# A change to a kernel

A Trainium2 kernel in raw Bass. Each change is traced through the code before it is run; then its result is given, and at the end why.

## The inputs

From the reference program:

~~~python
kernel_name = 'mk_flamingo_gated_d2_seqx_r4_598e35'
~~~

The reference program's inputs, by name, type and shape:

~~~text
x: float32 [8, 112, 256]
ctx_1024: float32 [8, 375, 256]
g_xattn: float32 [2]
g_ffn: float32 [2]
L0_ffn_w1: float32 [1024, 256]
L0_ffn_conv_w: float32 [1024, 1, 3]
L0_ffn_conv_b: float32 [1024]
L0_ffn_w2: float32 [256, 1024]
L1_xattn_Wq: float32 [256, 256]
L1_xattn_bq: float32 [256]
L1_xattn_Wk: float32 [256, 256]
L1_xattn_bk: float32 [256]
L1_xattn_Wv: float32 [256, 256]
L1_xattn_bv: float32 [256]
L1_xattn_Wo: float32 [256, 256]
L1_xattn_bo: float32 [256]
L1_ffn_input_patterns: float32 [2048, 256]
L1_ffn_process_input_weights: float32 [1024, 2048]
L1_ffn_process_values: float32 [1024, 128]
L1_ffn_output_input_weights: float32 [2048, 128]
L1_ffn_output_patterns: float32 [2048, 256]
~~~

## The kernel

This version passes the check below. Parts that the changes do not touch are left out, as marked.

~~~python
import numpy as np
import concourse.bass as bass
from concourse import mybir
from contextlib import ExitStack
F32, BF16, I32 = mybir.dt.float32, mybir.dt.bfloat16, mybir.dt.int32
ALU = mybir.AluOpType
ACT = mybir.ActivationFunctionType
AX = mybir.AxisListType
B, S, D, SC = 8, 112, 256, 375
DH = D // 128
KB, RB = 16, 24
CT = 4
T = S + KB - 1
HID, HT = 1024, 8
NH, HD = 16, 16
KC, KCH = 125, 3
K_PARTS = (0, 1, 0, 1, 0, 2)
Q_PARTS = (0, 0, 1, 1, 2, 0)
SR = HD * len(K_PARTS)
LAG = 5
VW = NH * (HD + 1) + 15
NI, NP, NO, DPV = 2048, 1024, 2048, 128
NIT, NPT, NOT = NI // 128, NP // 128, NO // 128
BIG = 1.0e30
MAGIC = 12582912.0
TOK = B * S
SIGNALLED_BY_RESULT = ("expand", "ffn_down", "wo", "pattern", "output", "spread")
class Group:
    def __init__(self, name, banks, nth, nth_drain, before):
        self.name, self.banks, self.nth, self.nth_drain, self.before = name, banks, nth, nth_drain, before
class PsumPlan:
    def __init__(self, nbanks):
        self.uses = [0] * nbanks
        self.drains = [0] * nbanks
        self.last = [None] * nbanks
        self.groups = {}
    def add(self, name, *banks):
        before = []
        for b in banks:
            if self.last[b] is not None and self.last[b] not in before:
                before.append(self.last[b])
        self.uses[banks[0]] += 1
        if (name if isinstance(name, str) else name[0]) not in SIGNALLED_BY_RESULT:
            self.drains[banks[0]] += 1
        g = Group(name, banks, self.uses[banks[0]], self.drains[banks[0]], before)
        for b in banks:
            self.last[b] = g
        self.groups[name] = g
    def __getitem__(self, name):
        return self.groups[name]
def plan_psum():
    p = PsumPlan(8)
    n = [0]
    def ring(name, banks=tuple(range(8))):
        p.add(name, banks[n[0] % len(banks)])
        n[0] += 1
    for h in range(DH):
        for half in range(2):
# ... lines 59 to 89 left out
    for half in range(2):
        ring(("sxbc", half))
    for c in range(HT):
        for half in range(2):
            ring(("ffn_up", c, half))
    for half in range(2):
        ring(("hmaxT", half))
    for half in range(2):
# ... lines 98 to 101 left out
        for half in range(2):
            ring(("lnT2", h, half))
    for half in range(2):
        for t in range(2):
            ring(("qT", t, half))
    for f in range(-LAG - 1, 4 * B + 4):
        if 0 <= f + LAG + 1 < 4 * B:
            p.add(("qstack", f + LAG + 1), 3)
        if 0 <= f + LAG < 4 * B:
            for i in range(4):
                p.add(("smax", f + LAG, i), (4 * (f + LAG) + i) % 3)
        if 0 <= f < 4 * B:
            for c in range(KCH):
                p.add(("scoreT", f, c), 4 + (KCH * f + c) % 2)
            if f % 4 == 1:
                p.add(("pv", f // 4), 6)
        if f >= 4 and f % 4 >= 1:
            p.add((("pvT", "oT", "wo")[f % 4 - 1], f // 4 - 1), 7)
        if 0 <= f + 1 < 4 * B:
            p.add(("negT", f + 1), 7)
    n[0] = 0
    for h in range(DH):
        for half in range(2):
            ring(("lnT3", h, half))
    for m in range(NIT // 2):
        ring(("patT", m))
    for i in range(NIT):
        for half in range(2):
            ring(("pattern", i, half))
    for m in range(NOT // 4):
        ring(("oiwT", m))
    n[0] = 0
    for p_ in range(NPT):
        for m in range(NIT // 4):
            ring(("piwT", p_, m), (0, 1, 2, 3))
    for k in range(3):
        p.add(("actT", k), 7)
        for r in range(16):
            p.add(("count", k, r), 4 + r % 2)
        p.add(("ties", k), 6)
# ... lines 142 to 156 left out
def build_program(nc, x_in, ctx_in, g_xattn, g_ffn, w1_in, conv_w, conv_b, w2_in,
# ... lines 158 to 161 left out
    with ctx:
        class Region:
            def __init__(self, start):
                self.at = start
            def take(self, name, shape, dt=F32):
                size = int(np.prod(shape[1:])) * (2 if dt == BF16 else 4)
                h = nc.alloc_sbuf_tensor_at(name, list(shape), dt, offset=self.at)
                self.at += (size + 31) // 32 * 32
                return h
        top = (nc.sbuf_base + 63) // 64 * 64
        ra = Region(top)
        ident = ra.take("ident", [128, 128])
# ... lines 174 to 189 left out
        eps = ra.take("eps", [128, 1])
# ... lines 191 to 193 left out
        bn6 = ra.take("bn6", [S, B, 6])
        mv = ra.take("mv", [S, B, 2])
        sd = ra.take("sd", [S, B])
        rstd = ra.take("rstd", [S, B])
# ... lines 198 to 215 left out
        actscr = ra.take("actscr", [128, D])
        rw = Region(ra.at)
        w1T = rw.take("w1T", [128, DH, HID], BF16)
        w2T = rw.take("w2T", [128, HT, D], BF16)
        wqP = rw.take("wqP", [128, DH, D])
        wkP = rw.take("wkP", [128, DH, D])
        wvT = rw.take("wvT", [128, DH, D])
        woT = rw.take("woT", [128, DH, D])
        piw = Region(ra.at).take("piw", [128, 2, NI])
        rk = Region(rw.at)
        ks = rk.take("ks", [128, 3, NH, SC], BF16)
        kx = rk.take("kx", [128, 2, SC])
        kp = rk.take("kp", [128, 2, 3, SC], BF16)
        v1 = rk.take("v1", [KC, KCH, B, VW])
        rn = Region(rw.at)
        wnat = rn.take("wnat", [128, 4, 2, D])
        w1n = rn.take("w1n", [128, 2048])
        w2n = rn.take("w2n", [128, 2048])
        tern = [rn.take(f"tern{i}", [128, 2048], BF16) for i in range(2)]
        ln0 = rn.take("ln0", [S, B, D])
        ln0T = rn.take("ln0T", [128, DH, TOK])
        rl = Region(rw.at)
        piwT = rl.take("piwT", [128, NIT, NP])
        ln3 = rl.take("ln3", [S, B, D])
        c0 = max(rk.at, rl.at)
        rc = Region(c0)
        ctxP = rc.take("ctxP", [128, CT, B, D])
        rz = Region(c0)
        LG = rz.take("LG", [128, T, 50], BF16)
        UU = rz.take("UU", [128, T, 50], BF16)
        PR = rz.take("PR", [128, T + 1, 50], BF16)
        rx = Region(max(rc.at, rz.at))
        ctxT = Region(rx.at).take("ctxT", [128, DH, B, KB * RB])
        ctx2 = rx.take("ctx2", [128, CT, B, D])
        rd = Region(rx.at)
        dist = Region(rd.at).take("dist", [S, B, KB, RB])
        rp = Region(rd.at)
        dwave = rd.take("dwave", [128, T, RB])
        skewed = Region(max(rd.at, rx.at + 4 * B * KB * RB)).take("skewed", [T, B, KB, RB])
        rd.at = max(rd.at, rx.at + 4 * B * KB * RB)
        R = rd.take("R", [128, T + 1, RB + 1])
# ... lines 257 to 261 left out
        rf = Region(c0)
        hs = rf.take("hs", [128, HT, TOK])
        ln1 = rf.take("ln1", [S, B, D])
        qx = rf.take("qx", [S, B, D], BF16)
        qxT = rf.take("qxT", [128, DH, TOK], BF16)
        sxbc = rf.take("sxbc", [128, TOK])
        hb = rf.take("hb", [128, 2, B, S + 2])
        ct0 = rf.take("ct0", [128, 2, TOK])
        hmax = rf.take("hmax", [128, TOK])
        hmax2 = rf.take("hmax2", [128, TOK])
        s2bc = rf.take("s2bc", [128, TOK])
        q2 = rf.take("q2", [128, HT, TOK], BF16)
        rt = Region(c0)
        re_ = Region(rt.at)
        ln2 = rt.take("ln2", [S, B, D])
        ln2T = rt.take("ln2T", [128, DH, TOK])
        E = re_.take("E", [KC, 6, 4 * S])
        rt.at = max(rt.at, re_.at)
        qx32 = rt.take("qx32", [128, 2, TOK])
        qp = rt.take("qp", [128, 2, 3, TOK], BF16)
        qs = rt.take("qs", [128, 3, NH, S], BF16)
        negm = rt.take("negm", [S, NH])
        negp = rt.take("negp", [S, 2, NH, 3], BF16)
        pvs = rt.take("pvs", [128, 4 * S])
        rs = rt.take("rs", [S, NH])
        o = rt.take("o", [S, NH, HD])
        oT = rt.take("oT", [128, DH, S])
        loads = Region(max(rd.at, rf.at) - 4 * (NIT * D + NOT * DPV + NOT * D + NPT * DPV))
        assert rt.at <= loads.at
        r1 = Region(c0)
        ln3T = r1.take("ln3T", [128, DH, TOK])
        patT = r1.take("patT", [128, DH, NI])
        oiwT = r1.take("oiwT", [128, NO])
        gel = r1.take("gel", [128, 2, 448])
        acts = [r1.take(f"acts{k}", [128, B * n]) for k, n in enumerate((NIT, NPT, NOT))]
        aT = r1.take("aT", [128, 128])
        key = r1.take("key", [128, 128], I32)
        sgn = r1.take("sgn", [128, 128], I32)
        khi = r1.take("khi", [128, 128])
        klo = r1.take("klo", [128, 128])
        kval = r1.take("kval", [128, 128])
        picked = kval
        reach = r1.take("reach", [128, 3, 128], BF16)
        cand = r1.take("cand", [128, 3])
# ... lines 306 to 328 left out
        patn = loads.take("patn", [128, NIT, D])
# ... lines 330 to 333 left out
        ps = [ctx.enter_context(nc.psum_tensor(f"ps{i}", [128, 512], F32))[:, :] for i in range(8)]
        def sem(name):
            return ctx.enter_context(nc.semaphore(name))
        filled = [sem(f"filled{i}") for i in range(8)]
        drained = [sem(f"drained{i}") for i in range(8)]
        def fill(ins, name):
            ins.then_inc(filled[plan[name].banks[0]], 1)
        def drain(ins, name):
            ins.then_inc(drained[plan[name].banks[0]], 1)
        def wait_filled(eng, name):
            g = plan[name]
            eng.wait_ge(filled[g.banks[0]], g.nth)
        def wait_drained(eng, name):
            kind = name if isinstance(name, str) else name[0]
            if kind == "expand":
                eng.wait_ge(x_ready, name[1] + 1)
            elif kind == "ffn_down":
                eng.wait_ge(x_ready, B + name[1] + 1)
            elif kind == "wo":
                eng.wait_ge(x_ready, 2 * B + name[1] + 1)
            elif kind == "spread":
                eng.wait_ge(x_ready, 3 * B + name[1] + 1)
            elif kind == "pattern":
                eng.wait_ge(gel_ready, 2 * name[1] + name[2] + 1)
            elif kind == "output":
                eng.wait_ge(acts_ready, 3)
            else:
                g = plan[name]
                eng.wait_ge(drained[g.banks[0]], g.nth_drain)
        def claim(eng, name):
            for g in plan[name].before:
                wait_drained(eng, g.name)
        def bank(name):
            return ps[plan[name].banks[0]]
        def bankb(name):
            return ps[plan[name].banks[0]][:, :].bitcast(BF16)
        names = ("x", "ctx0", "ctx1", "ctx2", "ctx3", "again", "attnW", "ffnW", "small", "biasP", "pat", "oiw", "opat", "pval", "piw0", "piw1")
        loaded = {n: sem(f"loaded_{n}") for n in names}
        (consts_ready, stored, tg_ready, var_ready, sd_ready, ln_ready, bb_ready, aa_ready,
# ... lines 373 to 382 left out
        stack_loaded = [sem(f"stack_loaded{i}") for i in range(3)]
        def counter(eng, s):
            n = [0]
            def did(ins):
                n[0] += 1
                ins.then_inc(s, 1)
                return n[0]
            def settle(upto=None):
                eng.wait_ge(s, n[0] if upto is None else upto)
            return did, settle
        def wait_values(eng, step):
            if step % 4 == 3:
                wait_filled(eng, ("pv", step // 4))
            else:
                eng.wait_ge(pv_part, 3 * (step // 4) + step % 4 + 1)
        def cells(t, n):
            return t[:, 0:B * n].rearrange("p (b n) -> p b n", b=B)
        def hand(ap, dims):
            return bass.AP(ap.tensor, ap.offset, [list(ap.ap[0])] + dims)
        NCTX = (4, 4, 4, 5)
        block = ctx.enter_context(nc.Block())
        @block.sync
        def _(sp):
            sp.dma_start(x[:, :, :], x_in.rearrange("b s d -> s b d")).then_inc(loaded["x"], 16)
            def load_context(dst, sems):
                for kt in range(CT):
                    for g in range(4):
                        row = RB * (4 * kt + g)
                        n = min(32, SC - row)
                        sp.dma_start(dst[32 * g:32 * g + n, kt, :, :],
                                     ctx_in[:, row:row + n, :].rearrange("b r d -> r b d")).then_inc(sems[kt], 16)
                        if n < 32:
                            sp.dma_start(dst[32 * g + n:32 * g + 32, kt, :, :],
                                         ctx_in[:, 0:32 - n, :].rearrange("b r d -> r b d")).then_inc(sems[kt], 16)
# ... lines 417 to 441 left out
            def load_stack(b):
                for j, part in enumerate(K_PARTS):
                    sp.dma_start(ks[HD * j:HD * j + HD, b % 3, :, :],
                                 key_parts[b, part].rearrange("(n d) s -> d n s", d=HD)
                                 ).then_inc(stack_loaded[b % 3], 16)
            for i in range(2):
                sp.wait_ge(parts_stored[i], 16 * B)
            for b in range(3):
                load_stack(b)
            sp.wait_ge(x_ready, 2 * B)
            wait_filled(sp, ("scoreT", 3, KCH - 1))
            load_stack(3)
            sp.dma_start(patn[:, :, :], pat_in.rearrange("(c p) d -> p c d", p=128)).then_inc(loaded["pat"], 16)
            wait_filled(sp, ("scoreT", 7, KCH - 1))
            load_stack(4)
# ... lines 457 to 461 left out
            for b in range(6, B):
                wait_filled(sp, ("scoreT", 4 * b - 9, KCH - 1))
                load_stack(b)
            sp.wait_ge(x_ready, 3 * B)
            for i in range(NPT):
                if i >= 2:
                    wait_filled(sp, ("piwT", i - 2, NIT // 4 - 1))
                sp.dma_start(piw[:, i % 2, :], piw_in[128 * i:128 * (i + 1), :]).then_inc(loaded[f"piw{i % 2}"], 16)
            for b in range(B):
                sp.wait_ge(x_ready, 3 * B + b + 1)
                sp.dma_start(out[b], x[:, b, :]).then_inc(stored, 16)
            sp.wait_ge(stored, 16 * B)
        @block.gpsimd
        def _(pool):
# ... lines 476 to 518 left out
            for i, w in enumerate((w1n, w2n)):
# ... lines 520 to 522 left out
                settle()
                pool.tensor_scalar(tern[i][:, :], w[:, :], 1.0, -1.0, ALU.min, ALU.max).then_inc(tern_ready, 1)
            for u in range(2 * B):
                wait_drained(pool, ("kT", u // B, u % B))
# ... lines 527 to 532 left out
                settle()
                pool.tensor_tensor(part[:, 2, :], x32, part[:, 1, :], ALU.subtract).then_inc(k_split, 1)
            pool.wait_ge(k_split, 2 * B)
            wait_filled(pool, ("ternT", 1, 1))
            pool.memset(ks[SR:SR + 3, :, :, :], 1.0).then_inc(k_ones, 1)
        @block.vector
        def _(dve):
            did, settle = counter(dve, vec)
            tt, ts, stt = dve.tensor_tensor, dve.tensor_scalar, dve.scalar_tensor_tensor
            def layernorm(n, src, dst):
                for b in range(B):
                    if n:
                        dve.wait_ge(x_ready, (n - 1) * B + b + 1)
                    did(dve.bn_stats(bn6[:, b, :], src[:, b, :]))
                settle()
                for b in range(B):
                    last = dve.bn_aggr(mv[:, b, :], bn6[:, b, :])
                    if b < B - 1:
                        did(last)
                last.then_inc(var_ready, 1)
                dve.wait_ge(sd_ready, n + 1)
                did(dve.reciprocal(rstd[:, :], sd[:, :]))
                settle()
                for b in range(B):
                    ts(dst[:, b, :], src[:, b, :], mv[:, b, 0:1], rstd[:, b:b + 1],
                       ALU.subtract, ALU.mult).then_inc(ln_ready, 1)
            dve.wait_ge(loaded["x"], 16)
            layernorm(0, x, ln0)
# ... lines 561 to 601 left out
            def choices():
                last = 2 * (RB - 1)
                for t0 in range(0, T, 3):
                    n = min(3, T - t0)
                    cd, cl, cu = R[:, t0:t0 + n, 0:RB], R[:, t0:t0 + n, 1:RB + 1], R[:, t0 + 1:t0 + n + 1, 0:RB]
                    G = hand(LG[:, t0, last + 2:last + 3], [[50, n], [-2, RB]])
                    L = hand(LG[:, t0, last + 1:last + 2], [[50, n], [-2, RB]])
                    U = hand(UU[:, t0, last + 2:last + 3], [[50, n], [-2, RB]])
# ... lines 610 to 617 left out
            def choose(complete):
                if at[0] < len(todo) and todo[at[0]][0] <= complete:
                    if at[1] is not None:
                        settle(at[1])
                    at[1] = did(todo[at[0]][1]())
                    at[0] += 1
            for t in range(T):
# ... lines 625 to 634 left out
                if t == 40:
                    wait_filled(dve, "wsum")
                    drain(ts(wmean[:, :], bank("wsum")[:, 0:2], 1.0 / (HID * D), 1e-5, ALU.mult, ALU.max), "wsum")
                    wait_drained(dve, "wsum")
                    dve.reciprocal(winv[:, :], wmean[:, :]).then_inc(winv_ready, 1)
            while at[0] < len(todo):
                choose(T)
# ... lines 642 to 671 left out
            for b in range(B):
                nm = ("expand", b)
                wait_filled(dve, nm)
                stt(x[:, b, :], bank(nm)[0:S, 0:D], tg[0:S, 0:1], x[:, b, :], ALU.mult, ALU.add).then_inc(x_ready, 1)
            layernorm(1, x, ln1)
            dve.wait_ge(ln_ready, 2 * B)
            did(dve.tensor_reduce(am[:, :], ln1[:, :, :], AX.X, ALU.max, apply_absolute_value=True))
            settle()
# ... lines 680 to 689 left out
            for b in range(B):
                ts(qx[:, b, :], ln1[:, b, :], MAGIC, None, ALU.subtract).then_inc(qx_ready, 1)
            dve.wait_ge(loaded["small"], 96)
            did(ts(cws[:, :, :], cw[:, :, :], wmean[:, 0:1], None, ALU.mult))
# ... lines 694 to 754 left out
            for c in range(HT):
                did(tt(hs[:, c, :], hs[:, c, :], s2bc[:, :], ALU.mult))
                if c:
                    ts(q2[:, c - 1, :], hs[:, c - 1, :], MAGIC, MAGIC, ALU.add, ALU.subtract).then_inc(q2_ready, 1)
                settle()
            ts(q2[:, HT - 1, :], hs[:, HT - 1, :], MAGIC, MAGIC, ALU.add, ALU.subtract).then_inc(q2_ready, 1)
            for b in range(B):
                nm = ("ffn_down", b)
                wait_filled(dve, nm)
                stt(x[:, b, :], bank(nm)[0:S, 0:D], sx[:, b:b + 1], x[:, b, :], ALU.mult, ALU.add).then_inc(x_ready, 1)
            layernorm(2, x, ln2)
            for half in range(2):
                for t in range(2):
                    wait_drained(dve, ("qT", t, half))
                    cols = slice(448 * half, 448 * half + 448)
                    did(tt(qx32[:, t, cols], qx32[:, t, cols], qp[:, t, 0, cols], ALU.subtract))
                    settle()
                    did(dve.tensor_copy(qp[:, t, 1, cols], qx32[:, t, cols]))
                    settle()
                    tt(qp[:, t, 2, cols], qx32[:, t, cols], qp[:, t, 1, cols], ALU.subtract).then_inc(q_split, 1)
            for f in range(-LAG, 4 * B + 4):
                b, t = f // 4 - 1, f % 4
                u = f + LAG
                for i in range(4):
                    if u < 4 * B:
                        nm = ("smax", u, i)
                        wait_filled(dve, nm)
                        n = 4 * (u % 4) + i
                        drain(dve.tensor_reduce(negm[:, n:n + 1], bank(nm)[0:S, 0:SC], AX.X, ALU.max, negate=True), nm)
                    if i == 1 and b >= 0 and t == 1:
                        nm = ("pvT", b)
                        wait_filled(dve, nm)
                        pvt = bank(nm)[0:S, :].rearrange("p (h e) -> p h e", e=32)
                        did(dve.reciprocal(rs[:, :], pvt[:, :, HD]))
                        settle()
                        drain(tt(o[:, :, :], pvt[:, :, 0:HD], rs[:, :].unsqueeze(2).broadcast_to([S, NH, HD]),
                                 ALU.mult), nm)
                    if i == 1 and b >= 0 and t == 3:
                        nm = ("wo", b)
                        wait_filled(dve, nm)
                        stt(x[:, b, :], bank(nm)[0:S, 0:D], tg[0:S, 1:2], x[:, b, :],
                            ALU.mult, ALU.add).then_inc(x_ready, 1)
                    if i == 2 and 0 <= f + 1 < 4 * B:
                        nm = ("negT", f + 1)
                        wait_filled(dve, nm)
                        n = 4 * ((f + 1) % 4)
                        drain(dve.tensor_copy(qs[SR:SR + 3, (f + 1) // 4 % 3, n:n + 4, :].rearrange("p n s -> p (n s)"),
                                              bank(nm)[SR:SR + 3, 0:4 * S]), nm)
                if u < 4 * B and u % 4 == 3:
                    for i in range(3):
                        wait_drained(dve, ("smax", u, i + 1))
                    part = negp[:, u // 4 % 2, :, :]
                    did(dve.tensor_copy(part[:, :, 0], negm[:, :]))
                    settle()
                    did(tt(negm[:, :], negm[:, :], part[:, :, 0], ALU.subtract))
                    settle()
                    did(dve.tensor_copy(part[:, :, 1], negm[:, :]))
                    settle()
                    tt(part[:, :, 2], negm[:, :], part[:, :, 1], ALU.subtract).then_inc(neg_ready, 1)
                    dve.wait_ge(neg_ready, u // 4 + 1)
            layernorm(3, x, ln3)
            a0 = cells(acts[0], NIT)
            for i in range(NIT):
                for half in range(2):
                    dve.wait_ge(gel_ready, 2 * i + half + 1)
                    dve.tensor_reduce(a0[:, 4 * half:4 * half + 4, i],
                                      gel[:, half, :].rearrange("p (b s) -> p b s", b=4),
                                      AX.X, ALU.add).then_inc(gel_used, 1)
            dve.wait_ge(gel_used, 2 * NIT)
            ts(acts[0][:, :], acts[0][:, :], 1.0 / S, 0.0, ALU.mult, ALU.add).then_inc(acts_ready, 1)
            def largest(k, lanes, keep):
                nm = ("actT", k)
                wait_filled(dve, nm)
                drain(dve.tensor_copy(aT[0:lanes, :], bank(nm)[0:lanes, 0:128]), nm)
                wait_drained(dve, nm)
                bits = aT[0:lanes, :].bitcast(I32)
                v = {"key": key, "sgn": sgn, "low": eq, "khi": khi, "klo": klo, "kval": kval, "cand": cand,
# ... lines 832 to 911 left out
            dve.wait_ge(acts_ready, 2)
            dve.tensor_reduce(pmx[:, :], cells(acts[1], NPT), AX.X, ALU.max).then_inc(pmx_ready, 1)
            wait_filled(dve, "pmaxT")
            drain(dve.tensor_reduce(pm8[:, :], bank("pmaxT")[0:B, 0:128], AX.X, ALU.max), "pmaxT")
            wait_drained(dve, "pmaxT")
            ts(pmd[:, :], ident[0:B, 0:B], pm8[:, 0:1], None, ALU.mult).then_inc(pmd_ready, 1)
            wait_filled(dve, "pmaxb")
            drain(tt(cells(esel, NPT), cells(acts[1], NPT),
# ... lines 920 to 935 left out
            for b in range(B):
                nm = ("spread", b)
                wait_filled(dve, nm)
                stt(x[:, b, :], bank(nm)[0:S, 0:D], tg[0:S, 3:4], x[:, b, :], ALU.mult, ALU.add).then_inc(x_ready, 1)
        @block.scalar
        def _(act):
            did, settle = counter(act, scl)
            fn = act.activation
            def root(n):
                act.wait_ge(var_ready, n + 1)
                fn(sd[:, :], mv[:, :, 1], ACT.Sqrt, bias=eps[0:S, 0:1]).then_inc(sd_ready, 1)
            act.wait_ge(consts_ready, 1)
            root(0)
            for b in range(B):
                act.wait_ge(ln_ready, b + 1)
                settle()
                ins = fn(actscr[0:S, 0:D], ln0[:, b, :], ACT.Square, accum_out=bb[:, b:b + 1])
# ... lines 953 to 1005 left out
            for u in range(2 * B):
# ... lines 1007 to 1013 left out
                drain(fn(kp[:, u % 2, 0, :], bank(nm)[:, 0:SC], ACT.Identity, bias=bkP[:, t:t + 1]), nm)
            fn(bqs[:, :], bqP[:, :], ACT.Copy, scale=HD ** -0.5).then_inc(scl, 1)
            for b in range(B):
                nm = ("path", b)
# ... lines 1018 to 1024 left out
            for c in range(HT + 1):
                if c < HT:
# ... lines 1027 to 1030 left out
                    fn(ct0[:, c % 2, :].rearrange("p (b s) -> p b s", b=B), hb[:, c % 2, :, 1:S + 1], ACT.Identity,
                       bias=cb[:, c:c + 1], scale=cws[:, c, 1:2]).then_inc(ct0_ready, 1)
                if c >= 1:
                    act.wait_ge(conv_done, c)
                    fn(hs[:, c - 1, :], ct0[:, (c - 1) % 2, :], ACT.Silu).then_inc(silu_done, 1)
            root(2)
            for h in range(DH):
                for half in range(2):
                    nm = ("lnT2", h, half)
                    wait_filled(act, nm)
                    drain(fn(ln2T[:, h, 448 * half:448 * half + 448], bank(nm)[:, 0:448], ACT.Copy), nm)
            for half in range(2):
                for t in range(2):
                    nm = ("qT", t, half)
                    wait_filled(act, nm)
                    cols = slice(448 * half, 448 * half + 448)
                    did(fn(qx32[:, t, cols], bank(nm)[:, 0:448], ACT.Identity, bias=bqs[:, t:t + 1], scale=HD ** -0.5))
                    drain(fn(qp[:, t, 0, cols], bank(nm)[:, 0:448], ACT.Identity, bias=bqs[:, t:t + 1],
                             scale=HD ** -0.5), nm)
            for f in range(-LAG - 1, 4 * B + 4):
                b, t = f // 4 - 1, f % 4
                u = f + LAG + 1
                for c in range(KCH):
                    if c == 1 and b >= 0 and t == 2:
                        nm = ("oT", b)
                        wait_filled(act, nm)
                        drain(fn(oT[:, :, :].rearrange("p h s -> p (h s)"), bank(nm)[:, 0:DH * S], ACT.Copy), nm)
                    if c == 2 and u < 4 * B:
                        nm = ("qstack", u)
                        wait_filled(act, nm)
                        n = 4 * (u % 4)
                        drain(fn(qs[0:SR, u // 4 % 3, n:n + 4, :].rearrange("p n s -> p (n s)"),
                                 bank(nm)[0:SR, 0:4 * S], ACT.Copy), nm)
                    if 0 <= f < 4 * B:
                        if c == 0 and f >= 2:
                            wait_values(act, f - 2)
                        nm = ("scoreT", f, c)
                        wait_filled(act, nm)
                        drain(fn(E[:, (KCH * f + c) % 6, :], bank(nm)[0:KC, 0:4 * S], ACT.Exp), nm)
                if b >= 0 and t == 0:
                    nm = ("pv", b)
                    wait_filled(act, nm)
                    drain(fn(pvs[:, :], bank(nm)[:, 0:4 * S], ACT.Copy), nm)
            root(3)
            for h in range(DH):
                for half in range(2):
                    nm = ("lnT3", h, half)
                    wait_filled(act, nm)
                    drain(fn(ln3T[:, h, 448 * half:448 * half + 448], bank(nm)[:, 0:448], ACT.Copy), nm)
            for m in range(NIT // 2):
                nm = ("patT", m)
                wait_filled(act, nm)
                drain(fn(patT[:, :, 256 * m:256 * m + 256], bank(nm)[:, :].rearrange("p (h n) -> p h n", h=DH),
                         ACT.Copy), nm)
            for i in range(NIT):
                for half in range(2):
                    nm = ("pattern", i, half)
                    wait_filled(act, nm)
                    if i >= 1:
                        act.wait_ge(gel_used, 2 * (i - 1) + half + 1)
                    fn(gel[:, half, :], bank(nm)[:, 0:448], ACT.Gelu).then_inc(gel_ready, 1)
            for m in range(NOT // 4):
                nm = ("oiwT", m)
                wait_filled(act, nm)
                drain(fn(oiwT[:, 512 * m:512 * m + 512], bank(nm)[:, :], ACT.Copy), nm)
            for i in range(NPT):
                for m in range(NIT // 4):
                    nm = ("piwT", i, m)
                    wait_filled(act, nm)
                    drain(fn(piwT[:, 4 * m:4 * m + 4, 128 * i:128 * i + 128],
                             bank(nm)[:, :].rearrange("p (c n) -> p c n", c=4), ACT.Copy), nm)
            for h in range(2):
                nm = ("process", h)
                wait_filled(act, nm)
                drain(fn(pact[:, 512 * h:512 * h + 512], bank(nm)[:, :], ACT.Copy), nm)
            for h in range(2):
                wait_drained(act, ("processT", h))
            fn(acts[1][:, :], praw[:, :], ACT.Gelu).then_inc(acts_ready, 1)
            wait_drained(act, "pmaxb")
            fn(esel[:, :], esel[:, :], ACT.Exp).then_inc(pexp_ready, 1)
            wait_filled(act, "output")
            fn(cells(acts[2], NOT), bank("output")[:, 0:B * NOT].rearrange("p (n b) -> p b n", b=B),
               ACT.Gelu).then_inc(acts_ready, 1)
        @block.tensor
        def _(pe):
            mm, tr = pe.matmul, pe.transpose
            def ln_transposes(n, name, src, dt_ident):
                for h in range(DH):
                    for half in range(2):
                        nm = (name, h, half)
                        claim(pe, nm)
                        for i in range(4):
                            b = 4 * half + i
                            pe.wait_ge(ln_ready, n * B + b + 1)
                            ins = tr(bank(nm)[:, S * i:S * i + S], src[:, b, 128 * h:128 * h + 128],
                                     ident[0:S, 0:S])
                        fill(ins, nm)
# ... lines 1128 to 1256 left out
            def token_rows(name, cols):
                for half in range(2):
                    nm = (name, half)
                    claim(pe, nm)
                    for i in range(4):
                        b = 4 * half + i
                        ins = mm(bank(nm)[:, S * i:S * i + S], cols[:, b:b + 1].broadcast_to([S, 128]),
                                 ident[0:S, 0:S], start=True, stop=True)
                    fill(ins, nm)
# ... lines 1266 to 1307 left out
            def queries(u):
                nm = ("qstack", u)
                claim(pe, nm)
                tile = u % 4 // 2
                pe.wait_ge(q_split, 2 * (u // (2 * B)) + tile + 1)
                for i in range(4):
                    for part in range(3):
                        ins = mm(bank(nm)[0:SR, S * i:S * i + S], pick[:, part, 4 * (u % 2) + i, :],
                                 qp[:, tile, part, S * (u // 4):S * (u // 4) + S],
                                 start=(part == 0), stop=(part == 2))
                fill(ins, nm)
            def scores_for_maximum(u, i):
                if i == 0:
                    wait_drained(pe, ("qstack", u))
                    if u % 4 == 0:
                        pe.wait_ge(stack_loaded[u // 4 % 3], 16 * len(K_PARTS) * (u // 12 + 1))
                nm = ("smax", u, i)
                claim(pe, nm)
                n = 4 * (u % 4) + i
                fill(mm(bank(nm)[0:S, 0:SC], qs[0:SR, u // 4 % 3, n, :], ks[0:SR, u // 4 % 3, n, :],
                        start=True, stop=True), nm)
            def scores_less_maximum(f, c):
                if c == 0:
                    wait_drained(pe, ("negT", f))
                nm = ("scoreT", f, c)
                claim(pe, nm)
                for i in range(4):
                    n = 4 * (f % 4) + i
                    ins = mm(bank(nm)[0:KC, S * i:S * i + S],
                             ks[0:SR + 3, f // 4 % 3, n, KC * c:KC * c + KC], qs[0:SR + 3, f // 4 % 3, n, :],
                             start=True, stop=True)
                fill(ins, nm)
            def value_products(f, c):
                b, t = f // 4, f % 4
                if t == 0 and c == 0:
                    claim(pe, ("pv", b))
                wait_drained(pe, ("scoreT", f, c))
                for g in range(4):
                    n = 4 * t + g
                    ins = mm(bank(("pv", b))[32 * g:32 * g + 32, S * t:S * t + S],
                             v1[:, c, b, (HD + 1) * n:(HD + 1) * n + 32],
                             E[:, (KCH * f + c) % 6, S * g:S * g + S],
                             start=(c == 0), stop=(c == KCH - 1))
                if c < KCH - 1:
                    return
                if t == 3:
                    fill(ins, ("pv", b))
                else:
                    ins.then_inc(pv_part, 1)
            def maxima(f):
                nm = ("negT", f)
                claim(pe, nm)
                pe.wait_ge(neg_ready, f // 4 + 1)
                for i in range(4):
                    ins = mm(bank(nm)[SR:SR + 3, S * i:S * i + S], negp[:, f // 4 % 2, 4 * (f % 4) + i, :],
                             identb[0:S, 0:S], start=True, stop=True)
                fill(ins, nm)
            pe.wait_ge(k_ones, 1)
            queries(0)
            for f in range(-LAG, 4 * B + 4):
                b, t = f // 4 - 1, f % 4
                ahead, now, behind = f + LAG < 4 * B, 0 <= f < 4 * B, 1 <= f <= 4 * B
                if ahead:
                    scores_for_maximum(f + LAG, 0)
                if now:
                    scores_less_maximum(f, 0)
                if ahead:
                    scores_for_maximum(f + LAG, 1)
                if b >= 0 and t == 1:
                    nm = ("pvT", b)
                    claim(pe, nm)
# ... lines 1379 to 1399 left out
                if ahead:
                    scores_for_maximum(f + LAG, 2)
                if f + LAG + 1 < 4 * B:
                    queries(f + LAG + 1)
                if 0 <= f + 1 < 4 * B:
                    maxima(f + 1)
                if behind:
                    value_products(f - 1, 1)
                if ahead:
                    scores_for_maximum(f + LAG, 3)
                if now:
                    scores_less_maximum(f, 2)
                if behind:
                    value_products(f - 1, 2)
            ln_transposes(3, "lnT3", ln3, ident)
            pe.wait_ge(loaded["pat"], 16)
            for m in range(NIT // 2):
                nm = ("patT", m)
                claim(pe, nm)
                for h in range(DH):
                    for i in range(2):
                        ins = tr(bank(nm)[:, 256 * h + 128 * i:256 * h + 128 * i + 128],
                                 patn[:, 2 * m + i, 128 * h:128 * h + 128], ident[:, :])
                fill(ins, nm)
            for h in range(DH):
                for half in range(2):
                    wait_drained(pe, ("lnT3", h, half))
            for i in range(NIT):
                wait_drained(pe, ("patT", i // 2))
                for half in range(2):
                    nm = ("pattern", i, half)
                    claim(pe, nm)
                    for h in range(DH):
                        ins = mm(bank(nm)[:, 0:448], patT[:, h, 128 * i:128 * i + 128],
                                 ln3T[:, h, 448 * half:448 * half + 448], start=(h == 0), stop=(h == DH - 1))
                    fill(ins, nm)
            pe.wait_ge(loaded["oiw"], 16)
            for m in range(NOT // 4):
                nm = ("oiwT", m)
                claim(pe, nm)
                for i in range(4):
                    ins = tr(bank(nm)[:, 128 * i:128 * i + 128], oiwn[:, 4 * m + i, :], ident[:, :])
                fill(ins, nm)
            def lanes_of(k):
                return B * (NIT, NPT, NOT)[k]
            def act_transpose(k):
                nm = ("actT", k)
                claim(pe, nm)
                pe.wait_ge(acts_ready, k + 1)
                fill(tr(bank(nm)[0:lanes_of(k), 0:128], acts[k][:, :], ident[:, :]), nm)
            def count(k, r):
                nm = ("count", k, r)
                n = lanes_of(k)
                claim(pe, nm)
                pe.wait_ge(cnt_ready, 16 * k + r + 1)
                fill(mm(bank(nm)[0:n, 0:3], same[k % 2][:, :], cnt[0:n, 0:3], start=True, stop=True), nm)
            def ties(k):
                nm = ("ties", k)
                n = lanes_of(k)
                claim(pe, nm)
                pe.wait_ge(tie_ready, k + 1)
                mm(bank(nm)[0:n, 0:1], same[k % 2][:, :], tie[0:n, 0:1], start=True, stop=False)
                fill(mm(bank(nm)[0:n, 0:1], under[k % 2][:, :], tie[0:n, 1:2], start=False, stop=True), nm)
            def sel_transpose(k):
                nm = ("selT", k)
                n = lanes_of(k)
                claim(pe, nm)
                pe.wait_ge(sel_ready, k + 1)
                src = sel if k == 1 else picked
                fill(tr(bank(nm)[:, 0:n], src[0:n, :], ident[0:n, 0:n]), nm)
# ... lines 1470 to 1527 left out
            for m in range(NOT // 4):
                wait_drained(pe, ("oiwT", m))
            for i in range(NOT):
                ins = mm(bank("output")[:, B * i:B * i + B], oiwT[:, 128 * i:128 * i + 128], agg[:, :], start=True,
# ... lines 1532 to 1551 left out
INPUTS = ["x", "ctx_1024", "g_xattn", "g_ffn", "L0_ffn_w1", "L0_ffn_conv_w", "L0_ffn_conv_b", "L0_ffn_w2",
# ... lines 1553 to 1555 left out
def kernel(**inputs):
# ... lines 1557 to 1560 left out
    for name in INPUTS:
        a = np.ascontiguousarray(inputs[name])
        arrays[f"in_{name}"] = a
        args.append(nc.dram_tensor(f"in_{name}", a.shape, mybir.dt.from_np(a.dtype), kind="ExternalInput").ap())
    args.append(nc.dram_tensor("out", (B, S, D), F32, kind="ExternalOutput").ap())
    args.append(nc.dram_tensor("key_parts", (B, 3, D, SC), BF16, kind="Internal").ap())
# ... lines 1567 to 1569 left out
~~~

## The check

Each version is built for the chip and then run in the instruction-level simulator with its race detector on. The run must end, and the outputs must be finite and agree with the reference within bounds. A version can fail by a data race, a semaphore race, a deadlock, NaN or inf, wrong values, a read of memory that it has not written, or a refusal by the build. The simulator fills memory that was never written with NaN and refuses most reads of bytes that still belong to an earlier tile.

## Change 1, to the kernel above

~~~diff
--- before.py
+++ after.py
@@ -18,6 +18,8 @@
 Q_PARTS = (0, 0, 1, 1, 2, 0)
 SR = HD * len(K_PARTS)
 LAG = 5
+HB = B // 2
+FREE = 4 * B - LAG
 VW = NH * (HD + 1) + 15
 NI, NP, NO, DPV = 2048, 1024, 2048, 128
 NIT, NPT, NOT = NI // 128, NP // 128, NO // 128
@@ -115,21 +117,24 @@
                 p.add(("scoreT", f, c), 4 + (KCH * f + c) % 2)
             if f % 4 == 1:
                 p.add(("pv", f // 4), 6)
+        if f in (FREE - 3, FREE - 2):
+            p.add(("lnT3", f - FREE + 3, 0), 3)
+        if FREE + 1 <= f < FREE + 5:
+            for m in range(2):
+                p.add(("patT", 2 * (f - FREE - 1) + m), 3)
+        if f >= 4 * B:
+            for i in range(2):
+                p.add(("pattern", 2 * (f - 4 * B) + i), i)
         if f >= 4 and f % 4 >= 1:
             p.add((("pvT", "oT", "wo")[f % 4 - 1], f // 4 - 1), 7)
         if 0 <= f + 1 < 4 * B:
             p.add(("negT", f + 1), 7)
-    n[0] = 0
+    for i in range(8, 2 * NIT):
+        p.add(("pattern", i), i % 2)
     for h in range(DH):
-        for half in range(2):
-            ring(("lnT3", h, half))
-    for m in range(NIT // 2):
-        ring(("patT", m))
-    for i in range(NIT):
-        for half in range(2):
-            ring(("pattern", i, half))
+        p.add(("lnT3", h, 1), 2 + h)
     for m in range(NOT // 4):
-        ring(("oiwT", m))
+        p.add(("oiwT", m), 4 + m)
     n[0] = 0
     for p_ in range(NPT):
         for m in range(NIT // 4):
@@ -224,6 +229,7 @@
         piw = Region(ra.at).take("piw", [128, 2, NI])
         rk = Region(rw.at)
         ks = rk.take("ks", [128, 3, NH, SC], BF16)
+        ks_end = rk.at - 2 * NH * SC
         kx = rk.take("kx", [128, 2, SC])
         kp = rk.take("kp", [128, 2, 3, SC], BF16)
         v1 = rk.take("v1", [KC, KCH, B, VW])
@@ -236,7 +242,6 @@
         ln0T = rn.take("ln0T", [128, DH, TOK])
         rl = Region(rw.at)
         piwT = rl.take("piwT", [128, NIT, NP])
-        ln3 = rl.take("ln3", [S, B, D])
         c0 = max(rk.at, rl.at)
         rc = Region(c0)
         ctxP = rc.take("ctxP", [128, CT, B, D])
@@ -277,7 +282,9 @@
         ln2T = rt.take("ln2T", [128, DH, TOK])
         E = re_.take("E", [KC, 6, 4 * S])
         rt.at = max(rt.at, re_.at)
+        queries_at = rt.at
         qx32 = rt.take("qx32", [128, 2, TOK])
+        after_queries = rt.at
         qp = rt.take("qp", [128, 2, 3, TOK], BF16)
         qs = rt.take("qs", [128, 3, NH, S], BF16)
         negm = rt.take("negm", [S, NH])
@@ -288,12 +295,16 @@
         oT = rt.take("oT", [128, DH, S])
         loads = Region(max(rd.at, rf.at) - 4 * (NIT * D + NOT * DPV + NOT * D + NPT * DPV))
         assert rt.at <= loads.at
-        r1 = Region(c0)
-        ln3T = r1.take("ln3T", [128, DH, TOK])
-        patT = r1.take("patT", [128, DH, NI])
+        patT = Region(ks_end).take("patT", [128, DH, NI])
+        ln3 = Region(re_.at).take("ln3", [S, HB, D])
+        early = Region(queries_at)
+        gel = early.take("gel", [128, 2, 448])
+        acts0 = early.take("acts0", [128, B * NIT])
+        ln3Ta = Region(max(rd.at, rf.at)).take("ln3Ta", [128, DH, HB * S])
+        r1 = Region(after_queries)
+        ln3T = [ln3Ta, r1.take("ln3Tb", [128, DH, HB * S])]
         oiwT = r1.take("oiwT", [128, NO])
-        gel = r1.take("gel", [128, 2, 448])
-        acts = [r1.take(f"acts{k}", [128, B * n]) for k, n in enumerate((NIT, NPT, NOT))]
+        acts = [acts0] + [r1.take(f"acts{k + 1}", [128, B * n]) for k, n in enumerate((NPT, NOT))]
         aT = r1.take("aT", [128, 128])
         key = r1.take("key", [128, 128], I32)
         sgn = r1.take("sgn", [128, 128], I32)
@@ -354,7 +365,7 @@
             elif kind == "spread":
                 eng.wait_ge(x_ready, 3 * B + name[1] + 1)
             elif kind == "pattern":
-                eng.wait_ge(gel_ready, 2 * name[1] + name[2] + 1)
+                eng.wait_ge(gel_ready, name[1] + 1)
             elif kind == "output":
                 eng.wait_ge(acts_ready, 3)
             else:
@@ -772,6 +783,30 @@
                     did(dve.tensor_copy(qp[:, t, 1, cols], qx32[:, t, cols]))
                     settle()
                     tt(qp[:, t, 2, cols], qx32[:, t, cols], qp[:, t, 1, cols], ALU.subtract).then_inc(q_split, 1)
+            def statistics(b):
+                dve.wait_ge(x_ready, 2 * B + b + 1)
+                did(dve.bn_stats(bn6[:, b, :], x[:, b, :]))
+            def aggregate(half):
+                settle()
+                for b in range(HB * half, HB * half + HB):
+                    last = dve.bn_aggr(mv[:, b, :], bn6[:, b, :])
+                    if b % HB < HB - 1:
+                        did(last)
+                last.then_inc(var_ready, 1)
+            def scale(half):
+                dve.wait_ge(sd_ready, 4 + half)
+                did(dve.reciprocal(rstd[:, HB * half:HB * half + HB], sd[:, HB * half:HB * half + HB]))
+                settle()
+            def normalise(b):
+                ts(ln3[:, b % HB, :], x[:, b, :], mv[:, b, 0:1], rstd[:, b:b + 1],
+                   ALU.subtract, ALU.mult).then_inc(ln_ready, 1)
+            a0 = cells(acts[0], NIT)
+            def mean_part(i):
+                dve.wait_ge(gel_ready, i + 1)
+                half = i // NIT
+                dve.tensor_reduce(a0[:, HB * half:HB * half + HB, i % NIT],
+                                  gel[:, i % 2, :].rearrange("p (b s) -> p b s", b=HB),
+                                  AX.X, ALU.add).then_inc(gel_used, 1)
             for f in range(-LAG, 4 * B + 4):
                 b, t = f // 4 - 1, f % 4
                 u = f + LAG
@@ -800,6 +835,18 @@
                         n = 4 * ((f + 1) % 4)
                         drain(dve.tensor_copy(qs[SR:SR + 3, (f + 1) // 4 % 3, n:n + 4, :].rearrange("p n s -> p (n s)"),
                                               bank(nm)[SR:SR + 3, 0:4 * S]), nm)
+                if t == 0 and 1 <= b <= B - 1:
+                    statistics(b - 1)
+                    if b == HB:
+                        aggregate(0)
+                if f == 4 * HB + 6:
+                    scale(0)
+                if f in (4 * HB + 6, 4 * HB + 7):
+                    for i in range(2):
+                        normalise(2 * (f - 4 * HB - 6) + i)
+                if f >= 4 * B:
+                    for i in range(2):
+                        mean_part(2 * (f - 4 * B) + i)
                 if u < 4 * B and u % 4 == 3:
                     for i in range(3):
                         wait_drained(dve, ("smax", u, i + 1))
@@ -812,14 +859,17 @@
                     settle()
                     tt(part[:, :, 2], negm[:, :], part[:, :, 1], ALU.subtract).then_inc(neg_ready, 1)
                     dve.wait_ge(neg_ready, u // 4 + 1)
-            layernorm(3, x, ln3)
-            a0 = cells(acts[0], NIT)
-            for i in range(NIT):
-                for half in range(2):
-                    dve.wait_ge(gel_ready, 2 * i + half + 1)
-                    dve.tensor_reduce(a0[:, 4 * half:4 * half + 4, i],
-                                      gel[:, half, :].rearrange("p (b s) -> p b s", b=4),
-                                      AX.X, ALU.add).then_inc(gel_used, 1)
+            statistics(B - 1)
+            aggregate(1)
+            mean_part(8)
+            mean_part(9)
+            scale(1)
+            for h in range(DH):
+                wait_filled(dve, ("lnT3", h, 0))
+            for b in range(HB, B):
+                normalise(b)
+            for i in range(10, 2 * NIT):
+                mean_part(i)
             dve.wait_ge(gel_used, 2 * NIT)
             ts(acts[0][:, :], acts[0][:, :], 1.0 / S, 0.0, ALU.mult, ALU.add).then_inc(acts_ready, 1)
             def largest(k, lanes, keep):
@@ -1047,9 +1097,34 @@
                     did(fn(qx32[:, t, cols], bank(nm)[:, 0:448], ACT.Identity, bias=bqs[:, t:t + 1], scale=HD ** -0.5))
                     drain(fn(qp[:, t, 0, cols], bank(nm)[:, 0:448], ACT.Identity, bias=bqs[:, t:t + 1],
                              scale=HD ** -0.5), nm)
+            def gelu(i):
+                nm = ("pattern", i)
+                wait_filled(act, nm)
+                if i >= 2:
+                    act.wait_ge(gel_used, i - 1)
+                fn(gel[:, i % 2, :], bank(nm)[:, 0:448], ACT.Gelu).then_inc(gel_ready, 1)
+            def tokens(h, half):
+                nm = ("lnT3", h, half)
+                wait_filled(act, nm)
+                drain(fn(ln3T[half][:, h, :], bank(nm)[:, 0:448], ACT.Copy), nm)
+            def half_root(half):
+                act.wait_ge(var_ready, 4 + half)
+                fn(sd[:, HB * half:HB * half + HB], mv[:, HB * half:HB * half + HB, 1], ACT.Sqrt,
+                   bias=eps[0:S, 0:1]).then_inc(sd_ready, 1)
             for f in range(-LAG - 1, 4 * B + 4):
                 b, t = f // 4 - 1, f % 4
                 u = f + LAG + 1
+                if f == 4 * HB + 5:
+                    half_root(0)
+                if f in (FREE - 2, FREE - 1):
+                    tokens(f - FREE + 2, 0)
+                if FREE + 1 <= f < FREE + 5:
+                    for i in range(2):
+                        m = 2 * (f - FREE - 1) + i
+                        nm = ("patT", m)
+                        wait_filled(act, nm)
+                        drain(fn(patT[:, :, 256 * m:256 * m + 256],
+                                 bank(nm)[:, :].rearrange("p (h n) -> p h n", h=DH), ACT.Copy), nm)
                 for c in range(KCH):
                     if c == 1 and b >= 0 and t == 2:
                         nm = ("oT", b)
@@ -1071,24 +1146,15 @@
                     nm = ("pv", b)
                     wait_filled(act, nm)
                     drain(fn(pvs[:, :], bank(nm)[:, 0:4 * S], ACT.Copy), nm)
-            root(3)
-            for h in range(DH):
-                for half in range(2):
-                    nm = ("lnT3", h, half)
-                    wait_filled(act, nm)
-                    drain(fn(ln3T[:, h, 448 * half:448 * half + 448], bank(nm)[:, 0:448], ACT.Copy), nm)
-            for m in range(NIT // 2):
-                nm = ("patT", m)
-                wait_filled(act, nm)
-                drain(fn(patT[:, :, 256 * m:256 * m + 256], bank(nm)[:, :].rearrange("p (h n) -> p h n", h=DH),
-                         ACT.Copy), nm)
-            for i in range(NIT):
-                for half in range(2):
-                    nm = ("pattern", i, half)
-                    wait_filled(act, nm)
-                    if i >= 1:
-                        act.wait_ge(gel_used, 2 * (i - 1) + half + 1)
-                    fn(gel[:, half, :], bank(nm)[:, 0:448], ACT.Gelu).then_inc(gel_ready, 1)
+                if f >= 4 * B:
+                    gelu(2 * (f - 4 * B))
+                    gelu(2 * (f - 4 * B) + 1)
+            half_root(1)
+            for i in range(8, 2 * NIT):
+                if i == 14:
+                    tokens(0, 1)
+                    tokens(1, 1)
+                gelu(i)
             for m in range(NOT // 4):
                 nm = ("oiwT", m)
                 wait_filled(act, nm)
@@ -1361,6 +1427,30 @@
                 for i in range(4):
                     ins = mm(bank(nm)[SR:SR + 3, S * i:S * i + S], negp[:, f // 4 % 2, 4 * (f % 4) + i, :],
                              identb[0:S, 0:S], start=True, stop=True)
+                fill(ins, nm)
+            def token_transposes(h, half):
+                nm = ("lnT3", h, half)
+                claim(pe, nm)
+                for i in range(HB):
+                    pe.wait_ge(ln_ready, 3 * B + HB * half + i + 1)
+                    ins = tr(bank(nm)[:, S * i:S * i + S], ln3[:, i, 128 * h:128 * h + 128], ident[0:S, 0:S])
+                fill(ins, nm)
+            def pattern_transposes(m):
+                nm = ("patT", m)
+                claim(pe, nm)
+                for h in range(DH):
+                    for i in range(2):
+                        ins = tr(bank(nm)[:, 256 * h + 128 * i:256 * h + 128 * i + 128],
+                                 patn[:, 2 * m + i, 128 * h:128 * h + 128], ident[:, :])
+                fill(ins, nm)
+            def pattern_product(i):
+                nm = ("pattern", i)
+                claim(pe, nm)
+                wait_drained(pe, ("patT", i % NIT // 2))
+                for h in range(DH):
+                    wait_drained(pe, ("lnT3", h, i // NIT))
+                    ins = mm(bank(nm)[:, 0:448], patT[:, h, 128 * (i % NIT):128 * (i % NIT) + 128],
+                             ln3T[i // NIT][:, h, :], start=(h == 0), stop=(h == DH - 1))
                 fill(ins, nm)
             pe.wait_ge(k_ones, 1)
             queries(0)
@@ -1411,28 +1501,21 @@
                     scores_less_maximum(f, 2)
                 if behind:
                     value_products(f - 1, 2)
-            ln_transposes(3, "lnT3", ln3, ident)
-            pe.wait_ge(loaded["pat"], 16)
-            for m in range(NIT // 2):
-                nm = ("patT", m)
-                claim(pe, nm)
-                for h in range(DH):
-                    for i in range(2):
-                        ins = tr(bank(nm)[:, 256 * h + 128 * i:256 * h + 128 * i + 128],
-                                 patn[:, 2 * m + i, 128 * h:128 * h + 128], ident[:, :])
-                fill(ins, nm)
-            for h in range(DH):
-                for half in range(2):
-                    wait_drained(pe, ("lnT3", h, half))
-            for i in range(NIT):
-                wait_drained(pe, ("patT", i // 2))
-                for half in range(2):
-                    nm = ("pattern", i, half)
-                    claim(pe, nm)
+                if f in (FREE - 3, FREE - 2):
+                    token_transposes(f - FREE + 3, 0)
+                if f == FREE + 1:
+                    pe.wait_ge(loaded["pat"], 16)
+                if FREE + 1 <= f < FREE + 5:
+                    pattern_transposes(2 * (f - FREE - 1))
+                    pattern_transposes(2 * (f - FREE - 1) + 1)
+                if f >= 4 * B:
+                    pattern_product(2 * (f - 4 * B))
+                    pattern_product(2 * (f - 4 * B) + 1)
+            for i in range(8, 2 * NIT):
+                if i == 14:
                     for h in range(DH):
-                        ins = mm(bank(nm)[:, 0:448], patT[:, h, 128 * i:128 * i + 128],
-                                 ln3T[:, h, 448 * half:448 * half + 448], start=(h == 0), stop=(h == DH - 1))
-                    fill(ins, nm)
+                        token_transposes(h, 1)
+                pattern_product(i)
             pe.wait_ge(loaded["oiw"], 16)
             for m in range(NOT // 4):
                 nm = ("oiwT", m)
~~~

### Trace

1. The hunks, in order.
 - Constants `HB = 4`, `FREE = 27`.
 - `plan_psum`: `lnT3` half 0 and `patT` move to bank 3 inside the f loop; `pattern` gets one index, banks 0/1; `lnT3` half 1 takes banks 2 and 3; `oiwT` takes banks 4 to 7.
 - SBUF: `ks_end`, `ln3` leaves `rl`, `patT` goes over the third slot of `ks`, `ln3` after `E`, `gel`/`acts0` over `qx32`, `ln3Ta` at the very end, `ln3Tb` and the rest from `after_queries`.
 - `wait_drained` for `pattern`: `gel_ready >= name[1] + 1`.
 - Vector: `statistics`, `aggregate`, `scale`, `normalise`, `mean_part`, in the loop and after it.
 - Scalar: `gelu`, `tokens`, `half_root`, `patT` copies inside the f loop.
 - Tensor: `token_transposes`, `pattern_transposes`, `pattern_product` at the end of each f step.

2. SBUF overlaps. `E` is 6·448·4 = 10752 bytes from `c0`, and `ln3` is 4096, so it ends at 14848, below `queries_at` = `c0`+15360. It covers old `ln2T` bytes, whose last readers are the `qT` products; the vector engine waits for `("qT", t, half)` to drain before its split. `gel` and `acts0` need 3584+512 bytes of the 7168 of `qx32`, which is dead after `q_split`. These places close.

3. `patT` over `ks`. One slot is 16·375·2 = 12000 bytes and `rk.at` after `ks` is start+36000, so `ks_end` = start+24000, the start of slot 2. Slot 2 holds stacks 2 and 5; stack 5 is last read by `scoreT` at f = 23. `patT` is 16384 bytes, so it also covers `kx` (3008) and 1376 bytes of `kp`, both finished before the stacks load. `patT` is written from f = 28. `piwT` later covers `patT`, but the scalar engine writes it only after `piwT` fills, behind every pattern product on the tensor engine, whose matmuls the Trainium skill states complete in program order. Closed.

4. Space. `c0` falls by 2656 bytes (73728 to 71072 after `rw`), and `ln3Ta` adds 3584, a net 928. The total cannot be formed, as parts of `ra` and `rd` are left out; growth is small.

5. Layer norm counters. Three calls of `layernorm` leave `var_ready`, `sd_ready` at 3. At f = 20, b = 4, `statistics(3)` waits x_ready 2B+4 = 20, supplied by `wo` 3 at f = 19; `aggregate(0)` raises `var_ready` to 4. The scalar engine at f = 21 waits 4 and raises `sd_ready` to 4; the vector engine waits 4 at f = 22. `normalise` then raises `ln_ready` to 26 at f = 22 and 28 at f = 23. `token_transposes` at f = 24 waits 25 to 28. `last` of `aggregate` is ordered before `normalise` through `var_ready`, then `sd_ready`. Closed.

6. Bank 3 order. Plan: `qstack` 30 and `lnT3(0,0)` at f = 24, `qstack` 31 and `lnT3(1,0)` at f = 25, then `patT` 0 to 7 in f = 28 to 31. Tensor issue matches: `queries(30)`, transposes, `queries(31)`, transposes. Scalar: `qstack` 30 at its f = 24, `tokens(0, 0)` at the start of f = 25, `qstack` 31 at c = 2, `tokens(1, 0)` at f = 26. The scalar step trails the tensor step by one for `lnT3`, so the wait at the top of f = 25 needs only the tensor engine's end of f = 24. That end needs `scoreT(24, 0)` drained in the scalar engine's f = 24. Closed.

7. The same question for `patT`: does the scalar engine trail by one step? Scalar: `if FREE + 1 <= f < FREE + 5:` with `m = 2 * (f - FREE - 1) + i`, at the top of the iteration. Tensor: `if FREE + 1 <= f < FREE + 5:` with `pattern_transposes(2 * (f - FREE - 1))`, after `value_products(f - 1, 2)`. Both use f = 28 for m = 0 and 1, so there is no trailing step.

8. Tensor at f = 28, before the transposes: `scores_less_maximum(f, 2)` runs `claim(pe, ("scoreT", 28, 2))`. Its bank is 4 + 86 % 2 = 4. The previous owner of bank 4 is `scoreT(28, 0)`, 4 + 84 % 2 = 4; `scoreT(28, 1)` is on 5. The claim waits for `drained[4]` to reach the `nth_drain` of `scoreT(28, 0)`.
 That drain is the `ACT.Exp` at c = 0 of the scalar engine's f = 28, and it sits after the `patT` block in the same iteration.

9. Can the scalar engine pass the block sooner? `wait_filled(act, ("patT", 0))` waits for `filled[3]` to reach the nth of `patT(0)`, one past `lnT3(1,0)`. All uses of bank 3 raise it once, in plan order, and the next one is `patT(0)` itself, filled only at the tensor engine's end of f = 28. Nothing else increments it early: `queries` stops at u = 31 in f = 25.
 Can the tensor engine pass? Only the scalar engine drains `scoreT`, and its queue is strict FIFO per the Trainium skill. So each waits on the other: the scalar engine for `patT(0)`, the tensor engine for `scoreT(28, 0)` drained. The left-out lines 1379-1399 precede these printed calls in the iteration and cannot move them. The cycle is reached on every schedule.

10. Remaining places. `gelu` stands at the end of scalar iterations from f = 32, where no `scoreT` remains, and each `pattern(i)` claims the one two back through `gel_ready >= i - 1`. `gel_used >= i - 1` guards the `gel` slot. After the loop, `mean_part(9)` needs no pattern product later than `pattern(9)`; the scalar `tokens(h, 1)` at i = 14 matches the tensor placement. The vector order `mean_part(8)`, `mean_part(9)`, `scale(1)` lets `gelu` run up to i = 11, and `normalise(4)` precedes `mean_part(10)`, so pattern 14 is reachable.

11. Weighing: memory placement and counts hold, but steps 8 and 9 give a certain two-engine cycle at f = 28, before any output of this phase. The forecast is a hang.

Verdict before the run: it deadlocks (chance of passing: 4 in 100).

### Result

The version deadlocked.

~~~text
DeadlockException: Deadlock detected!
simulate(): machine quiescent with 43 timeline(s) still parked — deadlock:
  core 0 I-3177: parked on SemWait { wait: SyncWait { sync_type: semaphore, id: 107, ant_name: Some("filled7"), wait_mode: sem_ge_imm, wait_value: Some(67), wait_reg: None }, receive_overhead_ns: 7 }
  core 0 I-341: parked on SemWait { wait: SyncWait { sync_type: semaphore, id: 147, ant_name: Some("x_ready"), wait_mode: sem_ge_imm, wait_value: Some(24), wait_reg: None }, receive_overhead_ns: 0 }
  core 0 I-4630: parked on SemWait { wait: SyncWait { sync_type: semaphore, id: 103, ant_name: Some("filled3"), wait_mode: sem_ge_imm, wait_value: Some(54), wait_reg: None }, receive_overhead_ns: 8 }
[cut]
~~~

## Trying a fix

Steps 7 to 9 found it. I-4630, parked on `filled3` >= 54, is likely the scalar wait for `patT` 0; the `filled7` 67 and `x_ready` 24 waits likely follow from it. The message is cut. The copies can trail by one iteration, as `tokens` does.

~~~diff
--- before.py
+++ after.py
@@ -1119,7 +1119,7 @@
                 if f in (FREE - 2, FREE - 1):
                     tokens(f - FREE + 2, 0)
-                if FREE + 1 <= f < FREE + 5:
+                if FREE + 2 <= f < FREE + 6:
                     for i in range(2):
-                        m = 2 * (f - FREE - 1) + i
+                        m = 2 * (f - FREE - 2) + i
                         nm = ("patT", m)
                         wait_filled(act, nm)
~~~

At f = 28 the scalar engine now runs its three `Exp` copies and the `pv` copy before `patT` 0 at f = 29, so the tensor engine reaches both transposes. The last copies fall at f = 32, before `gelu(0)`; the bank order is unchanged. The `gel`, `ln3` and second-half handshakes count through on paper. A fault in those places, hidden so far by the hang, is the remaining risk, and a modest one. Chance of passing: 85 in 100.

The patched version passed the check.

The run confirms that the trailing range removes the deadlock, and that the second-half handshakes, which the hang had hidden, pass the check; it was not run on a chip. The patch cures the fault. It places the `patT` copies one iteration later, still inside the f loop. The try also rested on the left-out lines 1379 to 1399, where `scoreT(28, 1)` must be filled; that nothing there waits for a `patT` copy is borne out only by the passing run. Moving the tensor engine's `loaded["pat"]` wait and its transposes to the top of the step would be another place, untested.

## Why change 1 failed

The rule comes from the code: each engine runs its stream in order, so a wait must not stand ahead of work that the waited-for engine needs first. In the original kernel the `patT` copies came after the whole loop, behind every score drain.

A chip would hang too (not run): the Trainium skill gives ScalarE a strict FIFO queue and lists unsatisfiable semaphore waits as a cause of hangs.

The trace in hindsight. The forecast of a hang was right. Step 8 decided it, with step 9 closing the cycle; both hold. Step 4 left the space total open because parts of `ra` and `rd` are left out; the version built and reached simulation, which settles that it fits.

To carry over. When work is moved into a software-pipelined loop that runs on several in-order engines, compare, for the same trip, where the consumer's wait and the producer's signal stand. A wait hangs if the producer, before it signals, needs directly or through another engine something that the consumer does only after that wait, in the same trip or a later one.
